# Channel-wise multi-head cross-attention with residual and per-sample normalisation

A Trainium2 kernel in raw Bass, and a series of changes to it. Each change is traced through the code, then its result is given.

The kernel handles 32 batches as a software pipeline in which step t works on batches t to t - 5 at lags 0 to 5, unrolled by four, with the first and last steps traced as plain Python and the middle in a `Fori` loop. Scalar and Vector split the context into a rounded part and a remainder, PE builds the Gram matrix from them, and further small products give the scores, the softmax and one folded 128 x 128 matrix that is applied to `x`. Vector, PE and Pool then form mean, variance, gain and shift, Scalar writes the normalised tile into `out_sb`, and SP loads `x` and the context and stores the result. Some small tiles alternate by step parity, the large ones have four slots, and PSUM holds `g_ps`, `ps_ps`, `rm_ps` and `st_ps` in one bank each and `o_ps` in four. All order between engines comes from counting semaphores, most of them raised once or twice per batch.

## The reference

~~~python
import numpy as np
import jax
import jax.numpy as jnp
def _softmax(x, axis=-1):
    return jax.nn.softmax(x, axis=axis)
def _gelu(x):
    return jax.nn.gelu(x, approximate=True)
def _silu(x):
    return jax.nn.silu(x)
def _sigmoid(x):
    return jax.nn.sigmoid(x)
def _layernorm(x, axis=-1, eps=1e-05):
    m = jnp.mean(x, axis=axis, keepdims=True)
    v = jnp.var(x, axis=axis, keepdims=True)
    return (x - m) / jnp.sqrt(v + eps)
def _scatter_add(tgt, idx, src, axis=0):
    return tgt.at[idx].add(src)
def _segment_sum(src, seg, n):
    return jax.ops.segment_sum(src, seg, n)
kernel_name = 'mk_xattn_seq_d1_seqx_r4_5ea32c'
def setup_inputs(seed: int=0):
    np.random.seed(seed)
    _w = jnp.asarray
    def _rec_inputs():
        import jax
        import jax.numpy as jnp
        _rk = jax.random.key(seed)
        x = -0.000125 + 0.9999 * jax.random.normal(jax.random.fold_in(_rk, 1), (32, 128, 1024), jnp.float32)
        _lenS = 128 - jax.random.randint(jax.random.fold_in(_rk, 7), (32,), 0, max(1, 128 // 4) + 1, jnp.int32)
        _lenS2 = 128 - jax.random.randint(jax.random.fold_in(_rk, 8), (32,), 0, max(1, 128 // 4) + 1, jnp.int32)
        _ctx_4096P = jax.random.normal(jax.random.fold_in(_rk, 11), (32, 16, 1024), jnp.float32)
        _ctx_4096c = jax.random.dirichlet(jax.random.fold_in(_rk, 511), 0.3 * jnp.ones((16,), jnp.float32), (32, 128))
        _ctx_4096t = jnp.einsum('bsk,bkd->bsd', _ctx_4096c, _ctx_4096P)
        _ctx_4096t = _ctx_4096t * jax.lax.rsqrt(jnp.mean(jnp.square(_ctx_4096t)) + 1e-12) * 0.953939
        ctx_4096 = -1.52775e-05 + 0.999936 * (_ctx_4096t + 0.3 * jax.random.normal(jax.random.fold_in(_rk, 611), (32, 128, 1024), jnp.float32))
        return (x, ctx_4096)
    x, ctx_4096 = _rec_inputs()
    def _L0_xattn_setup():
        import jax, jax.numpy as jnp
        import numpy as np
        NUM_HEADS = 8
        EPS = 1e-05
        def _conv1x1(W, b, t):
            return jnp.einsum('oc,bcl->bol', W, t) + b[None, :, None]
        key = jax.random.key(seed)
        ks = jax.random.split(key, 12)
        B, C, E, L = (16, 128, 128, 1024)
        s = lambda k, shape, sc=1.0: jax.random.normal(k, shape, dtype=jnp.float32) * sc
        return {'x': s(ks[0], (B, E, L)), 'y': s(ks[1], (B, C, L)), 'Wq': s(ks[2], (E, C), 0.02), 'bq': jnp.zeros((E,), jnp.float32), 'Wk': s(ks[3], (E, C), 0.02), 'bk': jnp.zeros((E,), jnp.float32), 'Wv': s(ks[4], (E, E), 0.02), 'bv': jnp.zeros((E,), jnp.float32), 'Wo': s(ks[5], (E, E), 0.02), 'bo': jnp.zeros((E,), jnp.float32), 'gn_w': jnp.ones((E,), jnp.float32), 'gn_b': jnp.zeros((E,), jnp.float32)}
    _L0_xattn_all = _L0_xattn_setup()
    _L0_xattn_in = {k: v for k, v in _L0_xattn_all.items() if k in ('Wq', 'bq', 'Wk', 'bk', 'Wv', 'bv', 'Wo', 'bo', 'gn_w', 'gn_b')}
    del _L0_xattn_all
    return {'x': x, 'ctx_4096': ctx_4096, 'L0_xattn_Wq': _L0_xattn_in['Wq'], 'L0_xattn_bq': _L0_xattn_in['bq'], 'L0_xattn_Wk': _L0_xattn_in['Wk'], 'L0_xattn_bk': _L0_xattn_in['bk'], 'L0_xattn_Wv': _L0_xattn_in['Wv'], 'L0_xattn_bv': _L0_xattn_in['bv'], 'L0_xattn_Wo': _L0_xattn_in['Wo'], 'L0_xattn_bo': _L0_xattn_in['bo'], 'L0_xattn_gn_w': _L0_xattn_in['gn_w'], 'L0_xattn_gn_b': _L0_xattn_in['gn_b']}
def reference(x, ctx_4096, L0_xattn_Wq, L0_xattn_bq, L0_xattn_Wk, L0_xattn_bk, L0_xattn_Wv, L0_xattn_bv, L0_xattn_Wo, L0_xattn_bo, L0_xattn_gn_w, L0_xattn_gn_b):
    import jax
    import jax.numpy as jnp
    def _L0_xattn_ref(x, y, Wq, bq, Wk, bk, Wv, bv, Wo, bo, gn_w, gn_b):
        import jax, jax.numpy as jnp
        import numpy as np
        NUM_HEADS = 8
        EPS = 1e-05
        def _conv1x1(W, b, t):
            return jnp.einsum('oc,bcl->bol', W, t) + b[None, :, None]
        B, E, Lx = x.shape
        H = NUM_HEADS
        Dh = E // H
        q = _conv1x1(Wq, bq, y).reshape(B, H, Dh, -1)
        k = _conv1x1(Wk, bk, y).reshape(B, H, Dh, -1)
        v = _conv1x1(Wv, bv, x).reshape(B, H, Dh, Lx)
        scores = jnp.einsum('bhdl,bhel->bhde', q, k) / jnp.sqrt(jnp.float32(E))
        attn = jax.nn.softmax(scores, axis=-1)
        out = jnp.einsum('bhde,bhel->bhdl', attn, v).reshape(B, E, Lx)
        o = _conv1x1(Wo, bo, out) + x
        mu = jnp.mean(o, axis=(1, 2), keepdims=True)
        var = jnp.var(o, axis=(1, 2), keepdims=True)
        o_hat = (o - mu) * jax.lax.rsqrt(var + EPS)
        return o_hat * gn_w[None, :, None] + gn_b[None, :, None]
    x = _L0_xattn_ref(x, ctx_4096, L0_xattn_Wq, L0_xattn_bq, L0_xattn_Wk, L0_xattn_bk, L0_xattn_Wv, L0_xattn_bv, L0_xattn_Wo, L0_xattn_bo, L0_xattn_gn_w, L0_xattn_gn_b)
    return x
_drawn_inputs = setup_inputs
def setup_inputs(seed=0):
    import zlib
    import numpy as np
    out = dict(_drawn_inputs(seed))
    spreads = {'L0_xattn_bq': (0.0, 0.575),
     'L0_xattn_bk': (0.0, 0.575),
     'L0_xattn_bv': (0.0, 0.678),
     'L0_xattn_bo': (0.0, 0.1),
     'L0_xattn_gn_w': (1.0, 0.2),
     'L0_xattn_gn_b': (0.0, 0.1)}
    factors = {'ctx_4096': 4.089, 'L0_xattn_Wq': 2.903, 'L0_xattn_Wk': 2.724}
    for name, (base, spread) in spreads.items():
        noise = np.random.default_rng([zlib.crc32(name.encode()), seed]).standard_normal(out[name].shape)
        drawn = base * np.exp(spread * noise) if base else spread * noise
        out[name] = jnp.asarray(drawn.astype(out[name].dtype))
    for name, factor in factors.items():
        out[name] = (out[name] * factor).astype(out[name].dtype)
    return out
~~~

## The kernel

This version passes the check below.

~~~python
from contextlib import ExitStack
import concourse.bass as bass
from concourse import mybir
ALU = mybir.AluOpType
ACT = mybir.ActivationFunctionType
F32 = mybir.dt.float32
F32R = mybir.dt.float32r
HEADS = 8
EPS = 1e-5
OFF_HEAD = 1e30
UNROLL = 4
N_CONST = 2
LAGS = 5
def xattn_groupnorm_kernel(nc, x, yT, weights, biases, columns, out):
    B, E, L = x.shape
    C = yT.shape[2]
    P = 128
    assert E == P and C == P and L % (4 * P) == 0 and B % UNROLL == 0
    DH = E // HEADS
    CH = L // P
    HALF = L // 2
    HCH = CH // 2
    HL = 2 * C + 2
    SCALE = float(E) ** -0.5
    with ExitStack() as ctx:
        def sb(name, shape, dt=F32):
            return ctx.enter_context(nc.sbuf_tensor(name, shape, dt))
        def ps(name, shape, dt=F32):
            return ctx.enter_context(nc.psum_tensor(name, shape, dt))
        def sem(name):
            return ctx.enter_context(nc.semaphore(name))
        y_sb = sb("y_sb", [P, UNROLL, CH, C])
        x_sb = sb("x_sb", [P, UNROLL, L])
        out_sb = sb("out_sb", [P, UNROLL, L])
        hl_sb = sb("hl_sb", [P, UNROLL, CH, HL], F32R)
        lsum4 = sb("lsum4", [P, CH // 2, C])
        lsum2 = sb("lsum2", [P, CH // 4, C])
        lsum = sb("lsum", [P, 2, C], F32R)
        b2_sb = sb("b2_sb", [P, C], F32R)
        g_sb = sb("g_sb", [P, C])
        s_sb = sb("s_sb", [P, 1])
        p_sb = sb("p_sb", [P, E])
        sbk_sb = sb("sbk_sb", [P, E])
        sc_sb = sb("sc_sb", [P, E])
        a_sb = sb("a_sb", [P, E])
        r_sb = sb("r_sb", [P, E])
        m_sb = sb("m_sb", [P, 2, E + 1])
        smin = sb("smin", [P, 2])
        zsum = sb("zsum", [P, 2])
        zinv = sb("zinv", [P, 2])
        bn = sb("bn", [P, 2, 2, 6])
        mv = sb("mv", [P, 2, 2])
        mrow = sb("mrow", [P, 2])
        dev = sb("dev", [P, 2])
        vrow = sb("vrow", [P, 2])
        veps = sb("veps", [P, 2])
        rstd = sb("rstd", [P, 2])
        nshift = sb("nshift", [P, 2])
        gain = sb("gain", [P, 2])
        shift = sb("shift", [P, 2])
        w_in = sb("w_in", [P, 4, P])
        wkT, woT, wv = w_in[:, 1, :], w_in[:, 2, :], w_in[:, 3, :]
        wqT = sb("wqT", [P, P])
        ident = sb("ident", [P, P + 1])
        ident_r = sb("ident_r", [P, P], F32R)
        onesn = sb("onesn", [P, P])
        ones_r = sb("ones_r", [P, 2], F32R)
        mask = sb("mask", [P, HEADS, DH])
        rows = sb("rows", [P, 2, E])
        bqB = sb("bqB", [P, E])
        bq_col = sb("bq_col", [P, 1])
        k0 = sb("k0", [P, E])
        cols = sb("cols", [P, 6])
        bkB = rows[:, 1, :]
        bq_raw, bv, bo, gn_w, gn_b = cols[:, 0:1], cols[:, 2:3], cols[:, 3:4], cols[:, 4:5], cols[:, 5:6]
        nhalf = sb("nhalf", [P, 1])
        warm = sb("warm", [P, 1])
        g_ps = ps("g_ps", [P, 512])
        ps_ps = ps("ps_ps", [P, 4, P])
        rm_ps = ps("rm_ps", [P, 512])
        st_ps = ps("st_ps", [P, 512])
        o_ps = ps("o_ps", [P, 2, L])
        p_ps, sc_ps, r_ps, m_ps = ps_ps[:, 0, :], ps_ps[:, 1, :], rm_ps[:, 0:P], rm_ps[:, 256:256 + E + 1]
        mu_ps, var_ps, s_ps = st_ps[:, 0:1], st_ps[:, 8:9], g_ps[:, 2 * C:2 * C + 1]
        y_in = [sem(f"y_in{k}") for k in range(UNROLL)]
        x_in = [sem(f"x_in{k}") for k in range(UNROLL)]
        out_done = [sem(f"out_done{k}") for k in range(UNROLL)]
        w_loaded = sem("w_loaded")
        c_loaded = sem("c_loaded")
        const_pool = sem("const_pool")
        const_dve = sem("const_dve")
        h_ready = sem("h_ready")
        l_ready = sem("l_ready")
        lsum4_ready = sem("lsum4_ready")
        lsum2_ready = sem("lsum2_ready")
        lsum_ready = sem("lsum_ready")
        hl_ready = sem("hl_ready")
        b2_copied = sem("b2_copied")
        g_ready = sem("g_ready")
        g_copied = sem("g_copied")
        s_copied = sem("s_copied")
        p_ready = sem("p_ready")
        p_copied = sem("p_copied")
        sbk_ready = sem("sbk_ready")
        sc_ready = sem("sc_ready")
        smin_ready = sem("smin_ready")
        exp_done = sem("exp_done")
        zinv_ready = sem("zinv_ready")
        a_ready = sem("a_ready")
        r_ready = sem("r_ready")
        r_copied = sem("r_copied")
        m_ready = sem("m_ready")
        m_copied = sem("m_copied")
        o_ready = sem("o_ready")
        bn_done = sem("bn_done")
        mv_ready = sem("mv_ready")
        mrow_ready = sem("mrow_ready")
        mu_ready = sem("mu_ready")
        dev_ready = sem("dev_ready")
        vrow_ready = sem("vrow_ready")
        var_ready = sem("var_ready")
        veps_ready = sem("veps_ready")
        rstd_ready = sem("rstd_ready")
        nshift_ready = sem("nshift_ready")
        gain_ready = sem("gain_ready")
        affine_ready = sem("affine_ready")
        normed = sem("normed")
        def has(t, lag):
            return not isinstance(t, int) or 0 <= t - lag < B
        def exists(t, lag):
            return not isinstance(t, int) or t - lag >= 0
        def late(t):
            return isinstance(t, int) and t > B
        def slot_count(t0, k, lag):
            return t0 * (16 // UNROLL) + 16 * ((k - lag) // UNROLL + 1)
        def pipeline(eng, step, begin=0, first=2 * UNROLL, end=B):
            for t in range(begin, first):
                step(t - t % UNROLL, t % UNROLL)
            with eng.Fori(first, end - UNROLL + 1, UNROLL) as t0:
                for k in range(UNROLL):
                    step(t0, k)
            for t in range(end, B + LAGS):
                step(t - t % UNROLL, t % UNROLL)
        def batch(dram, b):
            return dram[bass.ds(b, 1)].rearrange("a p l -> p (a l)")
        def batch_y(b):
            return yT[bass.ds(b, 1)].rearrange("a (p j) c -> p (a j c)", p=P)
        def y_slot(k):
            return y_sb[:, k, :, :].rearrange("p j c -> p (j c)")
        block = ctx.enter_context(nc.Block())
        @block.sync
        def _(sp):
            for k in range(UNROLL):
                sp.dma_start(y_slot(k), batch_y(k)).then_inc(y_in[k], 16)
            for k in range(UNROLL):
                sp.dma_start(x_sb[:, k, :], batch(x, k)).then_inc(x_in[k], 16)
            def step(t0, k):
                t = t0 + k
                if has(t + UNROLL - 1, 0) and exists(t, 1):
                    ky = (k - 1) % UNROLL
                    sp.wait_ge(l_ready, t * 2)
                    sp.dma_start(y_slot(ky), batch_y(t + UNROLL - 1)).then_inc(y_in[ky], 16)
                if has(t, 0) and exists(t, 4):
                    sp.wait_ge(o_ready, (t - (UNROLL - 1)) * 2)
                    sp.dma_start(x_sb[:, k, :], batch(x, t)).then_inc(x_in[k], 16)
                if has(t, 5):
                    ko = (k - 5) % UNROLL
                    sp.wait_ge(normed, t - 4)
                    sp.dma_start(batch(out, t - 5), out_sb[:, ko, :]).then_inc(out_done[ko], 16)
            pipeline(sp, step, end=B - UNROLL)
            for k in range(UNROLL):
                sp.wait_ge(out_done[k], 16 * (B // UNROLL))
        @block.gpsimd
        def _(pool):
            nc.gpsimd.memset(nhalf[:, :], -0.5).then_inc(const_pool, 1)
            nc.gpsimd.memset(ident[:, 0:P], 0.0).then_inc(const_pool, 1)
            nc.gpsimd.memset(mask[:, :, :], 0.0).then_inc(const_pool, 1)
            pool.wait_ge(const_pool, 3)
            nc.gpsimd.affine_select(out=ident[:, 0:P], in_=ident[:, 0:P], compare_op=ALU.not_equal, fill=1.0,
                                    base=0, pattern=[[-1, P]], channel_multiplier=1).then_inc(const_pool, 1)
            nc.gpsimd.affine_select(out=mask[:, :, :], in_=mask[:, :, :], compare_op=ALU.is_ge, fill=OFF_HEAD,
                                    base=0, pattern=[[-DH, HEADS], [0, DH]], channel_multiplier=1).then_inc(const_pool, 1)
            pool.wait_ge(const_pool, 5)
            nc.gpsimd.affine_select(out=mask[:, :, :], in_=mask[:, :, :], compare_op=ALU.is_ge, fill=OFF_HEAD,
                                    base=DH - 1, pattern=[[DH, HEADS], [0, DH]], channel_multiplier=-1).then_inc(const_pool, 1)
            def step(t0, k):
                t = t0 + k
                h = k % 2
                h1 = 1 - h
                if has(t, 5):
                    pool.wait_ge(dev_ready, t - 4)
                    nc.gpsimd.tensor_tensor(nshift[:, h1:h1 + 1], dev[:, h1:h1 + 1], mv[:, h1, 0:1],
                                            ALU.subtract).then_inc(nshift_ready, 1)
                    pool.wait_ge(veps_ready, t - 4)
                    nc.gpsimd.tensor_tensor(rstd[:, h1:h1 + 1], veps[:, h1:h1 + 1], nhalf[:, :], ALU.pow).then_inc(rstd_ready, 1)
                    pool.wait_ge(rstd_ready, t - 4)
                    nc.gpsimd.tensor_tensor(gain[:, h1:h1 + 1], rstd[:, h1:h1 + 1], gn_w, ALU.mult).then_inc(gain_ready, 1)
                    pool.wait_ge(c_loaded, 16 * N_CONST)
                    pool.wait_ge(nshift_ready, t - 4)
                    pool.wait_ge(gain_ready, t - 4)
                    nc.gpsimd.tensor_scalar(shift[:, h1:h1 + 1], nshift[:, h1:h1 + 1], gain[:, h1:h1 + 1], gn_b,
                                            ALU.mult, ALU.add).then_inc(affine_ready, 1)
                if has(t, 1):
                    low = hl_sb[:, (k - 1) % UNROLL, :, C:2 * C].bitcast(F32)
                    pool.wait_ge(l_ready, t * 2)
                    if exists(t, 2):
                        pool.wait_ge(lsum2_ready, t - 1)
                    nc.gpsimd.tensor_tensor(lsum4[:, :, :], low[:, 0:HCH, :], low[:, HCH:CH, :],
                                            ALU.add).then_inc(lsum4_ready, 1)
                    pool.wait_ge(lsum4_ready, t)
                    if exists(t, 2):
                        pool.wait_ge(lsum_ready, t - 1)
                    nc.gpsimd.tensor_tensor(lsum2[:, :, :], lsum4[:, 0:HCH // 2, :], lsum4[:, HCH // 2:HCH, :],
                                            ALU.add).then_inc(lsum2_ready, 1)
                    pool.wait_ge(lsum2_ready, t)
                    if exists(t, 3):
                        pool.wait_ge(g_ready, t - 2)
                    nc.gpsimd.tensor_tensor(lsum[:, h1, :], lsum2[:, 0, :], lsum2[:, 1, :], ALU.add).then_inc(lsum_ready, 1)
            pool.wait_ge(c_loaded, 16 * N_CONST)
            pipeline(pool, step)
        @block.scalar
        def _(act):
            act.wait_ge(const_pool, 1)
            nc.scalar.activation(warm[:, :], nhalf[:, :], ACT.Exp)
            act.dma_start(rows[:, :, :].rearrange("p v e -> p (v e)"),
                          biases.rearrange("(a v) e -> a (v e)", a=1).broadcast_to([P, 2 * E])).then_inc(c_loaded, 16)
            act.dma_start(cols[:, :], columns).then_inc(c_loaded, 16)
            act.dma_start(w_in[:, :, :].rearrange("p w c -> p (w c)"), weights).then_inc(w_loaded, 16)
            def step(t0, k):
                t = t0 + k
                h = k % 2
                h1 = 1 - h
                if has(t, 3):
                    act.wait_ge(smin_ready, t - 2)
                    nc.scalar.activation(a_sb[:, :], sc_sb[:, :], ACT.Exp, bias=smin[:, h1:h1 + 1], scale=-1.0,
                                         accum_out=zsum[:, h1:h1 + 1]).then_inc(exp_done, 1)
                def round_half(half):
                    chunks = slice(half * HCH, (half + 1) * HCH)
                    nc.scalar.copy(hl_sb[:, k, chunks, 0:C], y_sb[:, k, chunks, :]).then_inc(h_ready, 1)
                if has(t, 0):
                    act.wait_ge(y_in[k], slot_count(t0, k, 0))
                    if exists(t, 4):
                        act.wait_ge(g_ready, t - 3)
                    round_half(0)
                if has(t, 2):
                    if isinstance(t, int) and t == 2:
                        act.wait_ge(c_loaded, 16 * N_CONST)
                    act.wait_ge(s_copied, t - 1)
                    nc.scalar.mul(sbk_sb[:, :], bkB, s_sb[:, :]).then_inc(sbk_ready, 1)
                if has(t, 3):
                    act.wait_ge(r_ready, t - 2)
                    nc.scalar.copy(r_sb[:, :], r_ps).then_inc(r_copied, 1)
                if has(t, 5):
                    ko = (k - 5) % UNROLL
                    act.wait_ge(affine_ready, t - 4)
                    if exists(t, 9):
                        act.wait_ge(out_done[ko], slot_count(t0, k, 9))
                    nc.scalar.activation(out_sb[:, ko, :], o_ps[:, h1, :], ACT.Identity,
                                         bias=shift[:, h1:h1 + 1], scale=gain[:, h1:h1 + 1]).then_inc(normed, 1)
                if has(t, 1):
                    act.wait_ge(hl_ready, t)
                    nc.scalar.copy(b2_sb[:, :], g_ps[:, C:2 * C]).then_inc(b2_copied, 1)
                if has(t, 0):
                    round_half(1)
            pipeline(act, step, first=3 * UNROLL)
        @block.vector
        def _(dve):
            nc.vector.memset(onesn[:, :], 1.0 / E).then_inc(const_dve, 1)
            nc.vector.memset(ones_r[:, :].bitcast(F32), 1.0).then_inc(const_dve, 1)
            nc.vector.memset(hl_sb[:, :, :, 2 * C:HL].bitcast(F32), 1.0).then_inc(const_dve, 1)
            dve.wait_ge(const_pool, 6)
            nc.vector.tensor_copy(ident_r[:, :], ident[:, 0:P]).then_inc(const_dve, 1)
            def value(v):
                return v if isinstance(v, int) else dve.to_reg(v)
            def step(t0, k):
                t = t0 + k
                h = k % 2
                h1 = 1 - h
                if has(t, 4):
                    dve.wait_ge(m_ready, t - 3)
                    nc.vector.tensor_tensor(m_sb[:, h, :], m_ps, ident[:, :], ALU.add).then_inc(m_copied, 1)
                if has(t, 5):
                    dve.wait_ge(mu_ready, t - 4)
                    nc.vector.tensor_tensor(dev[:, h1:h1 + 1], mrow[:, h1:h1 + 1], mu_ps, ALU.subtract).then_inc(dev_ready, 1)
                    dve.wait_ge(dev_ready, t - 4)
                    nc.vector.scalar_tensor_tensor(out=vrow[:, h1:h1 + 1], in0=dev[:, h1:h1 + 1], scalar=dev[:, h1:h1 + 1],
                                                   in1=mv[:, h1, 1:2], op0=ALU.mult, op1=ALU.add).then_inc(vrow_ready, 1)
                if has(t, 3):
                    done = value(t - 2)
                    dve.wait_ge(const_dve, 9)
                    dve.wait_ge(sc_ready, done)
                    nc.vector.tensor_tensor_reduce(out=sc_sb[:, :], in0=sc_ps, in1=k0[:, :], scale=1.0,
                                                   scalar=3e38, op0=ALU.add, op1=ALU.min,
                                                   accum_out=smin[:, h1:h1 + 1]).then_inc(smin_ready, 1)
                def rest_half(b, half):
                    ky = (k + b) % UNROLL
                    chunks = slice(half * HCH, (half + 1) * HCH)
                    dve.wait_ge(h_ready, (t + b) * 2 + 1 + half)
                    nc.vector.tensor_tensor(hl_sb[:, ky, chunks, C:2 * C], y_sb[:, ky, chunks, :],
                                            hl_sb[:, ky, chunks, 0:C].bitcast(F32), ALU.subtract).then_inc(l_ready, 1)
                if has(t, 1):
                    rest_half(-1, 1)
                def inverse_sums():
                    dve.wait_ge(exp_done, t - 2)
                    nc.vector.reciprocal(zinv[:, h1:h1 + 1], zsum[:, h1:h1 + 1]).then_inc(zinv_ready, 1)
                def variance():
                    dve.wait_ge(var_ready, t - 4)
                    nc.vector.tensor_scalar(veps[:, h1:h1 + 1], var_ps, EPS, None, ALU.add).then_inc(veps_ready, 1)
                def gram():
                    dve.wait_ge(g_ready, t - 1)
                    nc.vector.tensor_tensor(g_sb[:, :], g_ps[:, 0:C], b2_sb[:, :].bitcast(F32), ALU.add).then_inc(g_copied, 1)
                    nc.vector.tensor_copy(s_sb[:, :], s_ps).then_inc(s_copied, 1)
                def statistics():
                    dve.wait_ge(o_ready, (t - 4) * 2 + 1)
                    nc.vector.bn_stats(bn[:, h, 0, :], o_ps[:, h, 0:HALF])
                    dve.wait_ge(o_ready, (t - 3) * 2)
                    nc.vector.bn_stats(bn[:, h, 1, :], o_ps[:, h, HALF:L]).then_inc(bn_done, 1)
                def query_product():
                    dve.wait_ge(s_copied, t - 1)
                    dve.wait_ge(p_ready, t - 1)
                    nc.vector.scalar_tensor_tensor(out=p_sb[:, :], in0=bqB[:, :], scalar=s_sb[:, :],
                                                   in1=p_ps, op0=ALU.mult, op1=ALU.add).then_inc(p_copied, 1)
                if has(t, 5) and late(t):
                    variance()
                if has(t, 3):
                    inverse_sums()
                if has(t, 5) and not late(t):
                    variance()
                if has(t, 3):
                    dve.wait_ge(zinv_ready, t - 2)
                    nc.vector.tensor_scalar(a_sb[:, :], a_sb[:, :], zinv[:, h1:h1 + 1], None, ALU.mult).then_inc(a_ready, 1)
                if has(t, 2):
                    gram()
                if has(t, 2) and late(t):
                    query_product()
                if has(t, 4):
                    statistics()
                if has(t, 2) and not late(t):
                    query_product()
                if has(t, 4):
                    done = value(t - 3)
                    dve.wait_ge(c_loaded, 16 * N_CONST)
                    dve.wait_ge(bn_done, done)
                    nc.vector.bn_aggr(mv[:, h, :], bn[:, h, :, :].rearrange("p a b -> p (a b)")).then_inc(mv_ready, 1)
                    dve.wait_ge(mv_ready, t - 3)
                    nc.vector.tensor_tensor(mrow[:, h:h + 1], m_sb[:, h, E:E + 1], mv[:, h, 0:1],
                                            ALU.add).then_inc(mrow_ready, 1)
                if has(t, 0):
                    rest_half(0, 0)
            step(0, 0)
            step(0, 1)
            dve.wait_ge(w_loaded, 16)
            nc.vector.tensor_scalar(wqT[:, :], w_in[:, 0, :], -SCALE, None, ALU.mult).then_inc(const_dve, 1)
            dve.wait_ge(c_loaded, 16 * N_CONST)
            nc.vector.tensor_scalar(bqB[:, :], rows[:, 0, :], -SCALE, None, ALU.mult).then_inc(const_dve, 1)
            nc.vector.tensor_scalar(bq_col[:, :], bq_raw, -SCALE * L, None, ALU.mult).then_inc(const_dve, 1)
            nc.vector.tensor_copy(ident[:, P:P + 1], bo).then_inc(const_dve, 1)
            dve.wait_ge(const_dve, 8)
            nc.vector.scalar_tensor_tensor(out=k0[:, :], in0=bkB, scalar=bq_col[:, :],
                                           in1=mask[:, :, :].rearrange("p h d -> p (h d)"),
                                           op0=ALU.mult, op1=ALU.add).then_inc(const_dve, 1)
            pipeline(dve, step, begin=2)
        @block.tensor
        def _(pe):
            pe.wait_ge(const_dve, 4)
            def product(dst, lhsT, rhs, start=True, stop=True, **more):
                return nc.tensor.matmul(dst, lhsT, rhs, start=start, stop=stop, **more)
            def step(t0, k):
                t = t0 + k
                h = k % 2
                h1 = 1 - h
                def products_of_x(half):
                    cols_of = slice(half * HALF, (half + 1) * HALF)
                    product(o_ps[:, h, cols_of], m_sb[:, h, 0:E], x_sb[:, k, cols_of]).then_inc(o_ready, 1)
                def variance():
                    pe.wait_ge(vrow_ready, t - 4)
                    product(var_ps, onesn[:, :], vrow[:, h1:h1 + 1]).then_inc(var_ready, 1)
                def query_product():
                    pe.wait_ge(g_copied, t - 1)
                    if exists(t, 3):
                        pe.wait_ge(smin_ready, t - 2)
                    product(p_ps, g_sb[:, :], wqT[:, :]).then_inc(p_ready, 1)
                def softmax_product():
                    pe.wait_ge(a_ready, t - 2)
                    if exists(t, 4):
                        pe.wait_ge(m_copied, t - 3)
                    product(r_ps, a_sb[:, :], woT).then_inc(r_ready, 1)
                def mean():
                    pe.wait_ge(mrow_ready, t - 3)
                    if exists(t, 5):
                        pe.wait_ge(veps_ready, t - 4)
                    product(mu_ps, onesn[:, :], mrow[:, h:h + 1]).then_inc(mu_ready, 1)
                if has(t, 5) and late(t):
                    variance()
                if has(t, 4):
                    pe.wait_ge(m_copied, t - 3)
                    pe.wait_ge(x_in[k], slot_count(t0, k, 4))
                    if exists(t, 6):
                        pe.wait_ge(normed, t - 5)
                    products_of_x(0)
                if has(t, 5) and not late(t):
                    variance()
                if has(t, 2):
                    pe.wait_ge(b2_copied, t - 1)
                    product(g_ps[:, 0:C], b2_sb[:, :], ident_r[:, :], start=False, skip_group_check=True)
                    pe.wait_ge(lsum_ready, t - 1)
                    product(g_ps[:, 2 * C:HL], lsum[:, h, :], ones_r[:, :], start=False,
                            skip_group_check=True).then_inc(g_ready, 1)
                if has(t, 3) and late(t):
                    softmax_product()
                if has(t, 2) and late(t):
                    query_product()
                if has(t, 4):
                    products_of_x(1)
                if has(t, 2) and not late(t):
                    query_product()
                if has(t, 3) and not late(t):
                    softmax_product()
                if has(t, 1):
                    kg = (k - 1) % UNROLL
                    pe.wait_ge(l_ready, t * 2)
                    if exists(t, 2):
                        pe.wait_ge(s_copied, t - 1)
                    for c in range(CH):
                        mm = product(g_ps[:, 0:HL], hl_sb[:, kg, c, 0:C], hl_sb[:, kg, c, :],
                                     start=(c == 0), stop=(c == CH - 1))
                    mm.then_inc(hl_ready, 1)
                if has(t, 3):
                    pe.wait_ge(r_copied, t - 2)
                    product(m_ps[:, 0:E], wv, r_sb[:, :])
                    product(m_ps[:, E:E + 1], r_sb[:, :], bv).then_inc(m_ready, 1)
                if has(t, 4) and not late(t):
                    mean()
                if has(t, 2):
                    pe.wait_ge(p_copied, t - 1)
                    pe.wait_ge(sbk_ready, t - 1)
                    product(sc_ps, p_sb[:, :], wkT, stop=False)
                    product(sc_ps, wqT[:, :], sbk_sb[:, :], start=False).then_inc(sc_ready, 1)
                if has(t, 4) and late(t):
                    mean()
            step(0, 0)
            step(0, 1)
            pe.wait_ge(w_loaded, 16)
            pe.wait_ge(c_loaded, 16 * N_CONST)
            pe.wait_ge(const_dve, 9)
            pipeline(pe, step, begin=2)
_INS = ['x', 'ctx', 'weights', 'biases', 'columns']
_OUTS = [((32, 128, 1024), 'float32')]
def kernel(x, ctx_4096, L0_xattn_Wq, L0_xattn_bq, L0_xattn_Wk, L0_xattn_bk, L0_xattn_Wv, L0_xattn_bv,
           L0_xattn_Wo, L0_xattn_bo, L0_xattn_gn_w, L0_xattn_gn_b):
    import numpy as _np
    import concourse.bacc as _bacc
    from concourse import mybir as _mybir
    from concourse.bass_utils import run_bass_kernel_spmd as _run
    Wq, Wk, Wv, Wo = (_np.asarray(w) for w in (L0_xattn_Wq, L0_xattn_Wk, L0_xattn_Wv, L0_xattn_Wo))
    laid_out = {
        "x": _np.asarray(x),
        "ctx": _np.swapaxes(_np.asarray(ctx_4096), 1, 2),
        "weights": _np.concatenate([Wq.T, Wk.T, Wo.T, Wv], axis=1),
        "biases": _np.stack([_np.asarray(v) for v in (L0_xattn_bq, L0_xattn_bk)]),
        "columns": _np.stack([_np.asarray(v) for v in (L0_xattn_bq, L0_xattn_bk, L0_xattn_bv, L0_xattn_bo,
                                                       L0_xattn_gn_w, L0_xattn_gn_b)], axis=1),
    }
    nc = _bacc.Bacc("TRN2", target_bir_lowering=False, num_devices=1)
    arrays, args = {}, []
    for name in _INS:
        a = _np.ascontiguousarray(laid_out[name])
        arrays[f"in_{name}_dram"] = a
        args.append(nc.dram_tensor(f"in_{name}_dram", a.shape, _mybir.dt.from_np(a.dtype), kind="ExternalInput").ap())
    for i, (shape, dtype) in enumerate(_OUTS):
        dt = _mybir.dt.from_np(_np.dtype(dtype))
        args.append(nc.dram_tensor(f"out_{i}_dram", shape, dt, kind="ExternalOutput").ap())
    xattn_groupnorm_kernel(nc, *args)
    r = _run(nc, [arrays], core_ids=[0])
    got = tuple(r.results[0][f"out_{i}_dram"] for i in range(len(_OUTS)))
    return got[0]
~~~

## The check

Each version is built for the chip and then run in the instruction-level simulator with its race detector on. The run must end, and the outputs must be finite and agree with the reference within bounds. A version can fail by a data race (a PSUM bank conflict among them), a semaphore race, a deadlock, NaN or inf, wrong values, a read of memory that it has not written, or a refusal by the build. The simulator fills memory that was never written with NaN and refuses most reads of bytes that still belong to an earlier tile.

## Change 1, to the kernel above

~~~diff
--- before.py
+++ after.py
@@ -125,12 +125,15 @@
         gain_ready = sem("gain_ready")
         affine_ready = sem("affine_ready")
         normed = sem("normed")
+        normed_dve = sem("normed_dve")
         def has(t, lag):
             return not isinstance(t, int) or 0 <= t - lag < B
         def exists(t, lag):
             return not isinstance(t, int) or t - lag >= 0
         def late(t):
-            return isinstance(t, int) and t > B
+            return isinstance(t, int) and t == B + 2
+        def last(t):
+            return isinstance(t, int) and t == B + LAGS - 1
         def slot_count(t0, k, lag):
             return t0 * (16 // UNROLL) + 16 * ((k - lag) // UNROLL + 1)
         def pipeline(eng, step, begin=0, first=2 * UNROLL, end=B):
@@ -163,13 +166,19 @@
                 if has(t, 0) and exists(t, 4):
                     sp.wait_ge(o_ready, (t - (UNROLL - 1)) * 2)
                     sp.dma_start(x_sb[:, k, :], batch(x, t)).then_inc(x_in[k], 16)
-                if has(t, 5):
+                if last(t):
+                    ko = (k - 5) % UNROLL
+                    for half, done in ((0, normed), (1, normed_dve)):
+                        part = slice(half * HALF, (half + 1) * HALF)
+                        sp.wait_ge(done, B if half == 0 else 1)
+                        sp.dma_start(batch(out, B - 1)[:, part], out_sb[:, ko, part]).then_inc(out_done[ko], 16)
+                elif has(t, 5):
                     ko = (k - 5) % UNROLL
                     sp.wait_ge(normed, t - 4)
                     sp.dma_start(batch(out, t - 5), out_sb[:, ko, :]).then_inc(out_done[ko], 16)
             pipeline(sp, step, end=B - UNROLL)
             for k in range(UNROLL):
-                sp.wait_ge(out_done[k], 16 * (B // UNROLL))
+                sp.wait_ge(out_done[k], 16 * (B // UNROLL + (k == (B - 1) % UNROLL)))
         @block.gpsimd
         def _(pool):
             nc.gpsimd.memset(nhalf[:, :], -0.5).then_inc(const_pool, 1)
@@ -222,10 +231,10 @@
         def _(act):
             act.wait_ge(const_pool, 1)
             nc.scalar.activation(warm[:, :], nhalf[:, :], ACT.Exp)
+            act.dma_start(w_in[:, :, :].rearrange("p w c -> p (w c)"), weights).then_inc(w_loaded, 16)
             act.dma_start(rows[:, :, :].rearrange("p v e -> p (v e)"),
                           biases.rearrange("(a v) e -> a (v e)", a=1).broadcast_to([P, 2 * E])).then_inc(c_loaded, 16)
             act.dma_start(cols[:, :], columns).then_inc(c_loaded, 16)
-            act.dma_start(w_in[:, :, :].rearrange("p w c -> p (w c)"), weights).then_inc(w_loaded, 16)
             def step(t0, k):
                 t = t0 + k
                 h = k % 2
@@ -255,12 +264,16 @@
                     act.wait_ge(affine_ready, t - 4)
                     if exists(t, 9):
                         act.wait_ge(out_done[ko], slot_count(t0, k, 9))
-                    nc.scalar.activation(out_sb[:, ko, :], o_ps[:, h1, :], ACT.Identity,
+                    part = slice(0, HALF if last(t) else L)
+                    nc.scalar.activation(out_sb[:, ko, part], o_ps[:, h1, part], ACT.Identity,
                                          bias=shift[:, h1:h1 + 1], scale=gain[:, h1:h1 + 1]).then_inc(normed, 1)
+                early = isinstance(t, int) and t < 2
+                if has(t, 0) and early:
+                    round_half(1)
                 if has(t, 1):
                     act.wait_ge(hl_ready, t)
                     nc.scalar.copy(b2_sb[:, :], g_ps[:, C:2 * C]).then_inc(b2_copied, 1)
-                if has(t, 0):
+                if has(t, 0) and not early:
                     round_half(1)
             pipeline(act, step, first=3 * UNROLL)
         @block.vector
@@ -331,11 +344,9 @@
                     nc.vector.tensor_scalar(a_sb[:, :], a_sb[:, :], zinv[:, h1:h1 + 1], None, ALU.mult).then_inc(a_ready, 1)
                 if has(t, 2):
                     gram()
-                if has(t, 2) and late(t):
-                    query_product()
                 if has(t, 4):
                     statistics()
-                if has(t, 2) and not late(t):
+                if has(t, 2):
                     query_product()
                 if has(t, 4):
                     done = value(t - 3)
@@ -347,6 +358,12 @@
                                             ALU.add).then_inc(mrow_ready, 1)
                 if has(t, 0):
                     rest_half(0, 0)
+                if last(t):
+                    ko = (k - 5) % UNROLL
+                    dve.wait_ge(affine_ready, B)
+                    dve.wait_ge(out_done[ko], slot_count(t0, k, 9))
+                    nc.vector.tensor_scalar(out_sb[:, ko, HALF:L], o_ps[:, h1, HALF:L], gain[:, h1:h1 + 1],
+                                            shift[:, h1:h1 + 1], ALU.mult, ALU.add).then_inc(normed_dve, 1)
             step(0, 0)
             step(0, 1)
             dve.wait_ge(w_loaded, 16)
@@ -408,11 +425,9 @@
                             skip_group_check=True).then_inc(g_ready, 1)
                 if has(t, 3) and late(t):
                     softmax_product()
-                if has(t, 2) and late(t):
-                    query_product()
                 if has(t, 4):
                     products_of_x(1)
-                if has(t, 2) and not late(t):
+                if has(t, 2):
                     query_product()
                 if has(t, 3) and not late(t):
                     softmax_product()
@@ -429,20 +444,18 @@
                     pe.wait_ge(r_copied, t - 2)
                     product(m_ps[:, 0:E], wv, r_sb[:, :])
                     product(m_ps[:, E:E + 1], r_sb[:, :], bv).then_inc(m_ready, 1)
-                if has(t, 4) and not late(t):
+                if has(t, 4):
                     mean()
                 if has(t, 2):
                     pe.wait_ge(p_copied, t - 1)
                     pe.wait_ge(sbk_ready, t - 1)
                     product(sc_ps, p_sb[:, :], wkT, stop=False)
                     product(sc_ps, wqT[:, :], sbk_sb[:, :], start=False).then_inc(sc_ready, 1)
-                if has(t, 4) and late(t):
-                    mean()
             step(0, 0)
             step(0, 1)
             pe.wait_ge(w_loaded, 16)
             pe.wait_ge(c_loaded, 16 * N_CONST)
-            pe.wait_ge(const_dve, 9)
+            pe.wait_ge(const_dve, 5)
             pipeline(pe, step, begin=2)
 _INS = ['x', 'ctx', 'weights', 'biases', 'columns']
 _OUTS = [((32, 128, 1024), 'float32')]
~~~

The change moves the late reordering to step B + 2, splits the last batch's normalisation and store between Scalar and Vector through normed_dve, reorders the constant loads, and lowers PE's const_dve wait to 5. Two things are to be checked: whether PE's operands are all complete once const_dve reaches 5, and whether out_done[ko] counts in the last step match both half stores and the final wait.

Vector raises `const_dve` to 4 with `onesn`, `ones_r`, the ones columns of `hl_sb` and `ident_r`, and to 5 with `wqT`. Counts 6 to 9 are `bqB`, `bq_col`, the last column of `ident`, and `k0`, which only Vector instructions read. PE's remaining constants `woT`, `wkT`, `wv` and `bv` lie behind `w_loaded` 16 and `c_loaded` 32. Five covers every constant that Vector makes for PE.

The last step is t = 36, so k = 0 and ko = 3, and `slot_count(t0, k, 9)` is 144 - 32 = 112: the seven stores of batches 3 to 27. Scalar and Vector both wait for it and read different banks of `o_ps[:, h1]`. SP stores the halves after `normed` 32 and `normed_dve` 1, giving 112 + 32 = 144, which the final wait names for slot 3. The other slots get eight stores, 128.

Step 34 is now the only late one. There Vector raises `vrow_ready` 30 before waiting for `var_ready` 30, and `a_ready` 32 before `statistics`, which fits PE's order. `mean` has one call for each t from 4 to 35.

Verdict: it passes the check.

Result: the version passed the check.

## Change 2, on top of change 1

~~~diff
--- before.py
+++ after.py
@@ -178,7 +178,7 @@
                     sp.dma_start(batch(out, t - 5), out_sb[:, ko, :]).then_inc(out_done[ko], 16)
             pipeline(sp, step, end=B - UNROLL)
             for k in range(UNROLL):
-                sp.wait_ge(out_done[k], 16 * (B // UNROLL + (k == (B - 1) % UNROLL)))
+                sp.wait_ge(out_done[k], 16 * (B // UNROLL))
         @block.gpsimd
         def _(pool):
             nc.gpsimd.memset(nhalf[:, :], -0.5).then_inc(const_pool, 1)
~~~

The change makes the sync engine's final wait the same for every slot, 16 * (B // UNROLL) on each out_done[k]. Two things are to be checked: whether the final out_done values waited for cover every store issued on each slot, including both halves of the last batch, and whether each half store of out_sb is issued only after its own normed or normed_dve count.

Slot 3 takes whole stores for batches 3, 7, up to 27: seven DMAs, 112 counts. At t = 36 the `last(t)` branch has ko = (0 - 5) % 4 = 3 and issues two half stores, each `.then_inc(out_done[ko], 16)`, so the slot ends at 144. Slots 0 to 2 take eight whole stores and end at 128. The new wait names 16 * (32 // 4) = 128 for all four.

Between the half stores SP waits only for `normed_dve`, never for the first store to land, so both can be in flight on `out_done3`. The Trainium skill's page "DMA: Bandwidth & Descriptors" says that a DMA's 16 counts come from engines finishing independently, and that two DMAs sharing a semaphore can fill each other's count. Either half, or a mixture, can lift 112 to 128.

Each half store does follow its own producer: columns 0 to 511 wait for `normed` 32, columns 512 to 1023 for `normed_dve` 1. The fault is the final wait: 128 identifies neither store, and SP can pass it with 16 counts outstanding, a semaphore race.

Verdict: it fails with a semaphore race.

Result: the version failed with a semaphore race.

~~~text
SemaphoreRace: SP (I-1736) waits for semaphore $111 out_done3 >= 128, which can be met by SP (I-226) (incremented it to 128) and also by SP (I-228) (incremented it to 144): on hardware the wait may pass after either.
~~~

## Change 3, to the kernel above

~~~diff
--- before.py
+++ after.py
@@ -216,16 +216,15 @@
                     if exists(t, 3):
                         pool.wait_ge(g_ready, t - 2)
                     nc.gpsimd.tensor_tensor(lsum[:, h1, :], lsum2[:, 0, :], lsum2[:, 1, :], ALU.add).then_inc(lsum_ready, 1)
-            pool.wait_ge(c_loaded, 16 * N_CONST)
             pipeline(pool, step)
         @block.scalar
         def _(act):
             act.wait_ge(const_pool, 1)
             nc.scalar.activation(warm[:, :], nhalf[:, :], ACT.Exp)
+            act.dma_start(cols[:, :], columns).then_inc(c_loaded, 16)
+            act.dma_start(w_in[:, :, :].rearrange("p w c -> p (w c)"), weights).then_inc(w_loaded, 16)
             act.dma_start(rows[:, :, :].rearrange("p v e -> p (v e)"),
                           biases.rearrange("(a v) e -> a (v e)", a=1).broadcast_to([P, 2 * E])).then_inc(c_loaded, 16)
-            act.dma_start(cols[:, :], columns).then_inc(c_loaded, 16)
-            act.dma_start(w_in[:, :, :].rearrange("p w c -> p (w c)"), weights).then_inc(w_loaded, 16)
             def step(t0, k):
                 t = t0 + k
                 h = k % 2
~~~

The change removes the Pool engine's c_loaded wait before its pipeline and issues the columns load first, then the weights, then the biases. Two things are to be checked: whether Pool's read of gn_w for gain is ordered after the columns load through veps_ready or rstd_ready, and whether each other reader of cols and rows follows the full c_loaded count whatever order the loads finish in.

Pool's `gain` instruction reads `gn_w`, a column of `cols`, first at t = 5, behind `pool.wait_ge(veps_ready, t - 4)` and the `rstd_ready` wait, both for 1. Vector raises `veps_ready` to 1 in its step 5, and Vector ran `dve.wait_ge(c_loaded, 16 * N_CONST)` before `pipeline(dve, step, begin=2)`. Its queue is in order, so a `veps_ready` of 1 exists only after `c_loaded` reached 32. The read of `gn_w` is ordered through that count, and the read of `gn_b` keeps its own `c_loaded` wait before `shift`.

`c_loaded` gets 16 from `rows` and 16 from `cols`; the weights count on `w_loaded`. Every `c_loaded` wait names 32, which needs all counts of both loads, so the finishing order cannot matter. Vector's `bqB`, `bq_col`, `ident` column and `k0` follow its wait. Scalar waits at t = 2 before it reads `bkB`, and PE waits before its pipeline reads `bv`. `wqT` and PE's weights sit behind `w_loaded` 16, the whole of that single load.

Verdict: it passes the check.

Result: the version passed the check.

## Change 4, to the kernel above

~~~diff
--- before.py
+++ after.py
@@ -169,7 +169,7 @@
                     sp.dma_start(batch(out, t - 5), out_sb[:, ko, :]).then_inc(out_done[ko], 16)
             pipeline(sp, step, end=B - UNROLL)
             for k in range(UNROLL):
-                sp.wait_ge(out_done[k], 16 * (B // UNROLL))
+                sp.wait_ge(out_done[k], 16 * (B // UNROLL + (k == (B - 1) % UNROLL)))
         @block.gpsimd
         def _(pool):
             nc.gpsimd.memset(nhalf[:, :], -0.5).then_inc(const_pool, 1)
~~~

The change raises the sync engine's final wait on the last batch's out_done slot by 16 and leaves the other slots' waits as they were. Two things are to be checked: whether each out_done[k] receives enough stores to reach the count its final wait names, and whether the step that stores batch B - 1 adds to the slot (B - 1) % UNROLL.

`out_done[k]` is raised in one place, SP's store under `if has(t, 5):`, one DMA of 16 per step. That condition holds for t = 5 to 36, which is 32 stores over four slots, eight per slot, so each semaphore ends at 128. The new final wait names 128 for slots 0 to 2, and for k = 3 it names 16 * (8 + 1) = 144.

Batch B - 1 = 31 is stored at t = 36, where t0 = 36, k = 0 and ko = (0 - 5) % 4 = 3, which is (B - 1) % UNROLL. The raised wait is on the slot that this step feeds. But the step issues a single DMA of the whole `out_sb[:, ko, :]`, and its 16 is already the eighth of slot 3's stores: batches 3, 7, up to 31.

The final loop stands after `pipeline(sp, step, end=B - UNROLL)`, so SP has no store left to issue, and no other engine raises `out_done`. SP waits for 144 on a semaphore that stops at 128, and the run cannot end: a deadlock.

Verdict: it deadlocks.

Result: the version deadlocked.

~~~text
DeadlockException: Deadlock detected!
simulate(): machine quiescent with 5 timeline(s) still parked — deadlock:
  The program has branches, so an instruction said to be still to come may never run.
  Core 0: SP is stuck at I-1731 (UnconditionalBranch, just after kernel.py:169): out_done3 (Sem111) is 128 and must be >= 144. Everything found on this core that adds to it has run; SP I-226 (DMACopy, kernel.py:169) is the last in program order.
  Core 0: PE is stuck at I-1739 (EventSemaphore, just after kernel.py:367): barrier_Pool_Activation_PE_DVE_SP_release (Sem97) is 0 and must be >= 1. PL I-1746 (EventSemaphore) would add 4, but comes 1 instruction after I-1745, where PL is stuck.
[cut]
~~~

## Change 5, on top of change 1

~~~diff
--- before.py
+++ after.py
@@ -425,9 +425,11 @@
                             skip_group_check=True).then_inc(g_ready, 1)
                 if has(t, 3) and late(t):
                     softmax_product()
+                if has(t, 2) and late(t):
+                    query_product()
                 if has(t, 4):
                     products_of_x(1)
-                if has(t, 2):
+                if has(t, 2) and not late(t):
                     query_product()
                 if has(t, 3) and not late(t):
                     softmax_product()
@@ -444,7 +446,7 @@
                     pe.wait_ge(r_copied, t - 2)
                     product(m_ps[:, 0:E], wv, r_sb[:, :])
                     product(m_ps[:, E:E + 1], r_sb[:, :], bv).then_inc(m_ready, 1)
-                if has(t, 4):
+                if has(t, 4) and not late(t):
                     mean()
                 if has(t, 2):
                     pe.wait_ge(p_copied, t - 1)
~~~

The change gives PE's query_product a late position ahead of products_of_x(1) and limits the call of mean to steps that are not late. Two things are to be checked: whether query_product is still issued once per batch with has(t, 2) and late(t) as defined, and whether mean is issued for every batch so that mu_ready reaches each count the Vector engine waits for.

`late(t)` is true only at t = B + 2 = 34. There `has(t, 2)` tests 0 <= 32 < 32, which is false, so the new early `query_product` never runs. The second call runs for t = 2 to 33, 32 times, at its old position, and `p_ready` is raised once per batch.

`mean` has one call in the step, now `if has(t, 4) and not late(t):`. `has(t, 4)` holds for t = 4 to 35, and t = 34 is excluded, so batch 30 gets no mean. After step 33 `mu_ready` stands at 30, and step 34 adds nothing.

In step 35 Vector reaches `dve.wait_ge(mu_ready, t - 4)`, which needs 31; only after it come `dev` and the instruction that raises `vrow_ready` to 31. PE in step 35 issues `products_of_x(0)` and then `variance()`, which waits for `vrow_ready` 31. PE's next `mean`, the only thing that could bring `mu_ready` to 31, stands behind that wait. Vector waits for PE and PE waits for Vector: a deadlock.

Verdict: it deadlocks.

Result: the version deadlocked.

~~~text
DeadlockException: Deadlock detected!
simulate(): machine quiescent with 21 timeline(s) still parked — deadlock:
  core 0 I-1236: parked on SemWait { wait: SyncWait { sync_type: semaphore, id: 142, ant_name: Some("mu_ready"), wait_mode: sem_ge_imm, wait_value: Some(31), wait_reg: None }, receive_overhead_ns: 7 }
  core 0 I-1238: parked on DeviceAcquire { device: Engine { engine: DVE, component: WAIT_STAGE }, role: OTHER, parts: DeviceParts { mask: 65535, mode: 0 } }
  core 0 I-1240: parked on DeviceAcquire { device: Engine { engine: DVE, component: WAIT_STAGE }, role: OTHER, parts: DeviceParts { mask: 65535, mode: 0 } }
  core 0 I-1242: parked on DeviceAcquire { device: Engine { engine: DVE, component: WAIT_STAGE }, role: OTHER, parts: DeviceParts { mask: 65535, mode: 0 } }
[cut]
~~~

## Change 6, on top of change 1

~~~diff
--- before.py
+++ after.py
@@ -451,11 +451,13 @@
                     pe.wait_ge(sbk_ready, t - 1)
                     product(sc_ps, p_sb[:, :], wkT, stop=False)
                     product(sc_ps, wqT[:, :], sbk_sb[:, :], start=False).then_inc(sc_ready, 1)
+                if has(t, 4) and late(t):
+                    mean()
             step(0, 0)
             step(0, 1)
             pe.wait_ge(w_loaded, 16)
             pe.wait_ge(c_loaded, 16 * N_CONST)
-            pe.wait_ge(const_dve, 5)
+            pe.wait_ge(const_dve, 9)
             pipeline(pe, step, begin=2)
 _INS = ['x', 'ctx', 'weights', 'biases', 'columns']
 _OUTS = [((32, 128, 1024), 'float32')]
~~~

The change adds a late-step call of mean after PE's score products and raises PE's const_dve wait before its pipeline from 5 to 9. Two things are to be checked: whether mu_ps is written and mu_ready raised exactly once per batch before dev reads it, and whether the Vector engine can bring const_dve to 9 without waiting on PE's later steps.

The version it starts from calls `mean()` under a plain `if has(t, 4):`, and that call stays. The new call fires at t = 34, the only late step, where `has(t, 4)` is true for batch 30. `has(t, 2)` is false there, so the two means follow each other directly. Each writes `mu_ps` and adds one: `mu_ready` goes to 31, then 32.

Vector in step 35 waits for `mu_ready` 31 and reads `mu_ps` for `dev`. The first mean satisfies that. The second waits only for `mrow_ready` 31 and `veps_ready` 30, both already reached, so nothing keeps its write away from Vector's read. The Trainium skill's page "PSUM — Partial Sum Buffer" says that two engines on one bank and quadrant collide; an equal value does not help. Step 36's wait for 32 is also met one mean too early, but step 35 comes first.

The `const_dve` wait holds: Vector's steps 0 and 1 need only `h_ready` 1 to 3 from Scalar, and counts 5 to 9 need only the loads and Vector's own count of 8. The doubled mean is a data race on `st_ps`.

Verdict: it fails with a data race.

Result: the version failed with a data race.

~~~text
PsumBankConflict: PSUM bank conflict (core 0): DVE READ(st_ps) and the earlier PE WRITE(st_ps) both use PSUM bank 3, partitions 0-31, and nothing orders them: the earlier instruction is PE instruction #636 and engine DVE is only synchronized with PE instructions through #635. Two engines may not access one 2048-byte PSUM bank within the same 32-partition quadrant at the same time, reads included and whether or not their bytes overlap (here partitions 0-127 on PE and 0-127 on DVE): the bank is one single-ported RAM per partition and the hardware does not arbitrate. On trn2 the NEFF runs to completion and NRT reports TRAINIUM_NC_ERROR_TYPE_PSUM_COLLISION (NRT_EXEC_COMPLETED_WITH_ERR, code 1004), a colliding read can return corrupted data and a colliding Activation or DVE write is mostly dropped; measured for every pairing of a PE write, an Activation read or write and a DVE read or write in one block, clean across quadrants and across banks. Order the two with a semaphore wait, or put them on different banks. (neuron-cc's scheduler fences such pairs, in a pass concourse does not run; Tile serializes the accesses to each PSUM bank.)
[cut]
~~~

## Change 7, on top of change 1

~~~diff
--- before.py
+++ after.py
@@ -11,6 +11,8 @@
 UNROLL = 4
 N_CONST = 2
 LAGS = 5
+WARM_UP = 12
+FILL = [3, 2, 4, 3, 0, 0]
 def xattn_groupnorm_kernel(nc, x, yT, weights, biases, columns, out):
     B, E, L = x.shape
     C = yT.shape[2]
@@ -134,6 +136,8 @@
             return isinstance(t, int) and t == B + 2
         def last(t):
             return isinstance(t, int) and t == B + LAGS - 1
+        def first_steps(t, which):
+            return isinstance(t, int) and t == which
         def slot_count(t0, k, lag):
             return t0 * (16 // UNROLL) + 16 * ((k - lag) // UNROLL + 1)
         def pipeline(eng, step, begin=0, first=2 * UNROLL, end=B):
@@ -196,6 +200,8 @@
                 t = t0 + k
                 h = k % 2
                 h1 = 1 - h
+                if isinstance(t, int) and t == 5:
+                    pool.wait_ge(c_loaded, 16 * N_CONST)
                 if has(t, 5):
                     pool.wait_ge(dev_ready, t - 4)
                     nc.gpsimd.tensor_tensor(nshift[:, h1:h1 + 1], dev[:, h1:h1 + 1], mv[:, h1, 0:1],
@@ -225,16 +231,15 @@
                     if exists(t, 3):
                         pool.wait_ge(g_ready, t - 2)
                     nc.gpsimd.tensor_tensor(lsum[:, h1, :], lsum2[:, 0, :], lsum2[:, 1, :], ALU.add).then_inc(lsum_ready, 1)
-            pool.wait_ge(c_loaded, 16 * N_CONST)
             pipeline(pool, step)
         @block.scalar
         def _(act):
             act.wait_ge(const_pool, 1)
             nc.scalar.activation(warm[:, :], nhalf[:, :], ACT.Exp)
+            act.dma_start(cols[:, :], columns).then_inc(c_loaded, 16)
             act.dma_start(w_in[:, :, :].rearrange("p w c -> p (w c)"), weights).then_inc(w_loaded, 16)
             act.dma_start(rows[:, :, :].rearrange("p v e -> p (v e)"),
                           biases.rearrange("(a v) e -> a (v e)", a=1).broadcast_to([P, 2 * E])).then_inc(c_loaded, 16)
-            act.dma_start(cols[:, :], columns).then_inc(c_loaded, 16)
             def step(t0, k):
                 t = t0 + k
                 h = k % 2
@@ -289,9 +294,11 @@
                 t = t0 + k
                 h = k % 2
                 h1 = 1 - h
-                if has(t, 4):
-                    dve.wait_ge(m_ready, t - 3)
-                    nc.vector.tensor_tensor(m_sb[:, h, :], m_ps, ident[:, :], ALU.add).then_inc(m_copied, 1)
+                def folded_matrix(b):
+                    dve.wait_ge(m_ready, t + b + 1)
+                    nc.vector.tensor_tensor(m_sb[:, (h + b) % 2, :], m_ps, ident[:, :], ALU.add).then_inc(m_copied, 1)
+                if has(t, 4) and not (isinstance(t, int) and t == B + 3):
+                    folded_matrix(-4)
                 if has(t, 5):
                     dve.wait_ge(mu_ready, t - 4)
                     nc.vector.tensor_tensor(dev[:, h1:h1 + 1], mrow[:, h1:h1 + 1], mu_ps, ALU.subtract).then_inc(dev_ready, 1)
@@ -326,6 +333,8 @@
                 def statistics():
                     dve.wait_ge(o_ready, (t - 4) * 2 + 1)
                     nc.vector.bn_stats(bn[:, h, 0, :], o_ps[:, h, 0:HALF])
+                    if late(t):
+                        folded_matrix(-3)
                     dve.wait_ge(o_ready, (t - 3) * 2)
                     nc.vector.bn_stats(bn[:, h, 1, :], o_ps[:, h, HALF:L]).then_inc(bn_done, 1)
                 def query_product():
@@ -379,9 +388,14 @@
             pipeline(dve, step, begin=2)
         @block.tensor
         def _(pe):
-            pe.wait_ge(const_dve, 4)
             def product(dst, lhsT, rhs, start=True, stop=True, **more):
                 return nc.tensor.matmul(dst, lhsT, rhs, start=start, stop=stop, **more)
+            def keep_busy(count):
+                for _ in range(count):
+                    product(o_ps[:, 1, 0:P], onesn[:, :], onesn[:, :])
+            pe.wait_ge(const_dve, 1)
+            keep_busy(WARM_UP)
+            pe.wait_ge(const_dve, 4)
             def step(t0, k):
                 t = t0 + k
                 h = k % 2
@@ -420,9 +434,15 @@
                 if has(t, 2):
                     pe.wait_ge(b2_copied, t - 1)
                     product(g_ps[:, 0:C], b2_sb[:, :], ident_r[:, :], start=False, skip_group_check=True)
+                    if first_steps(t, 2):
+                        keep_busy(FILL[1])
                     pe.wait_ge(lsum_ready, t - 1)
                     product(g_ps[:, 2 * C:HL], lsum[:, h, :], ones_r[:, :], start=False,
                             skip_group_check=True).then_inc(g_ready, 1)
+                if first_steps(t, 2):
+                    keep_busy(FILL[2])
+                if first_steps(t, 3):
+                    keep_busy(FILL[3])
                 if has(t, 3) and late(t):
                     softmax_product()
                 if has(t, 4):
@@ -440,6 +460,8 @@
                         mm = product(g_ps[:, 0:HL], hl_sb[:, kg, c, 0:C], hl_sb[:, kg, c, :],
                                      start=(c == 0), stop=(c == CH - 1))
                     mm.then_inc(hl_ready, 1)
+                if first_steps(t, 1):
+                    keep_busy(FILL[0])
                 if has(t, 3):
                     pe.wait_ge(r_copied, t - 2)
                     product(m_ps[:, 0:E], wv, r_sb[:, :])
@@ -451,6 +473,10 @@
                     pe.wait_ge(sbk_ready, t - 1)
                     product(sc_ps, p_sb[:, :], wkT, stop=False)
                     product(sc_ps, wqT[:, :], sbk_sb[:, :], start=False).then_inc(sc_ready, 1)
+                if first_steps(t, 2):
+                    keep_busy(FILL[4])
+                if first_steps(t, 3):
+                    keep_busy(FILL[5])
             step(0, 0)
             step(0, 1)
             pe.wait_ge(w_loaded, 16)
~~~

The change adds filler matmuls into o_ps, folds the last batch's matrix one step earlier inside statistics, moves Pool's c_loaded wait to step 5, and reorders the constant loads. Two things are to be checked: whether filler writes to o_ps[:, 1, 0:P] precede every product kept there, and whether folded_matrix(-3) gets its m_ready without a circular wait and overwrites m_sb only after its earlier readers.

`keep_busy` writes only `o_ps[:, 1, 0:P]`: 12 times before step 0, then 3, 6 and 3 times in steps 1 to 3; `FILL[4]` and `FILL[5]` are 0. Kept products reach `o_ps[:, 1]` first at step 5, with `start=True`. Matmuls complete in program order, and that half's first reader waits for `o_ready` 3. The step 1 fillers and the first two of step 2 fall inside an accumulation into `g_ps`, but the Trainium skill's page "PSUM — Partial Sum Buffer" limits what a starting matmul clears to its own bank.

At step 34 `folded_matrix(-3)` waits for `m_ready` 32. Vector has by then raised `m_copied` 31 and `a_ready` 32, all that `softmax_product` needs; Scalar's `r_copied` 32 then releases the products into `m_ps`. `mean`, needing Vector's later `mrow_ready` 31, stands behind them, so no circle forms.

The target is `m_sb[:, 1, :]`. PE's reads of it in step 33 ended at `o_ready` 60, which Vector awaited in that step; Vector's own read ended before `mu_ready` 30, awaited for `dev`. Step 35 skips its copy, so `m_copied` ends at 32. Pool's wait at t = 5 precedes its first `gn_w` read.

Verdict: it passes the check.

Result: the version passed the check.

## Change 8, on top of change 7

~~~diff
--- before.py
+++ after.py
@@ -466,22 +466,20 @@
                     pe.wait_ge(r_copied, t - 2)
                     product(m_ps[:, 0:E], wv, r_sb[:, :])
                     product(m_ps[:, E:E + 1], r_sb[:, :], bv).then_inc(m_ready, 1)
-                if has(t, 4):
+                if has(t, 4) and not late(t):
                     mean()
                 if has(t, 2):
                     pe.wait_ge(p_copied, t - 1)
                     pe.wait_ge(sbk_ready, t - 1)
                     product(sc_ps, p_sb[:, :], wkT, stop=False)
                     product(sc_ps, wqT[:, :], sbk_sb[:, :], start=False).then_inc(sc_ready, 1)
-                if first_steps(t, 2):
-                    keep_busy(FILL[4])
-                if first_steps(t, 3):
-                    keep_busy(FILL[5])
+                if has(t, 4) and late(t):
+                    mean()
             step(0, 0)
             step(0, 1)
             pe.wait_ge(w_loaded, 16)
             pe.wait_ge(c_loaded, 16 * N_CONST)
-            pe.wait_ge(const_dve, 5)
+            pe.wait_ge(const_dve, 9)
             pipeline(pe, step, begin=2)
 _INS = ['x', 'ctx', 'weights', 'biases', 'columns']
 _OUTS = [((32, 128, 1024), 'float32')]
~~~

The change gives mean a late position after PE's score products, removes the keep_busy calls for FILL[4] and FILL[5], and raises PE's const_dve wait to 9. Two things are to be checked: whether the two guarded calls issue mean exactly once per batch, in an order the Vector engine's waits allow, and whether const_dve reaches 9 without needing PE past its first two steps.

`late(t)` holds only at t = 34 and `has(t, 4)` at t = 4 to 35. The guards `not late(t)` and `late(t)` are complementary, so `mean` runs 31 times at the first position and once at the second: 32 calls, `mu_ready` 1 to 32. At t = 34 `has(t, 2)` is false, so no score product lies between the two positions.

That mean waits for `mrow_ready` 31 and `veps_ready` 30, which Vector raises in step 34 after waiting for `var_ready` 30, `o_ready` 61 and 62 and `m_ready` 32. PE issues the matmuls behind all of these earlier in the same step. Vector needs `mu_ready` 31 only in step 35. The removed `keep_busy` calls had counts of 0.

PE's wait for `const_dve` 9 stands after its steps 0 and 1. Vector's steps 0 and 1 wait for `h_ready` 1, 2 and 3, which Scalar raises before its first `hl_ready` wait. Counts 5 to 9 then need `w_loaded` 16, `c_loaded` 32 and Vector's own count of 8. None of them needs PE, so the wait is met.

Verdict: it passes the check.

Result: the version passed the check.

## Change 9, to the kernel above

~~~diff
--- before.py
+++ after.py
@@ -408,11 +408,9 @@
                             skip_group_check=True).then_inc(g_ready, 1)
                 if has(t, 3) and late(t):
                     softmax_product()
-                if has(t, 2) and late(t):
-                    query_product()
                 if has(t, 4):
                     products_of_x(1)
-                if has(t, 2) and not late(t):
+                if has(t, 2):
                     query_product()
                 if has(t, 3) and not late(t):
                     softmax_product()
@@ -429,7 +427,7 @@
                     pe.wait_ge(r_copied, t - 2)
                     product(m_ps[:, 0:E], wv, r_sb[:, :])
                     product(m_ps[:, E:E + 1], r_sb[:, :], bv).then_inc(m_ready, 1)
-                if has(t, 4) and not late(t):
+                if has(t, 4):
                     mean()
                 if has(t, 2):
                     pe.wait_ge(p_copied, t - 1)
~~~

The change issues PE's query_product after products_of_x(1) in every step and drops the late condition from the first call of mean. Two things are to be checked: whether the Vector engine's late query_product, placed before statistics, can get p_ready from the new PE order, and whether the calls of mean in step raise mu_ready and write mu_ps once per batch.

Here `late(t)` is t > B, and batch 31's `query_product` falls at t = 33. PE issues it after `softmax_product` and `products_of_x(1)`; the first waits for `a_ready` 31 and for `m_copied` 30, which PE awaited earlier in the step, the second for nothing. Vector raises `smin_ready` 31, `a_ready` 31 and, in `gram`, `g_copied` 32 before its own late `query_product` waits for `p_ready` 32. PE's product therefore runs and that wait is met.

`mean` now has the call `if has(t, 4):`, while `if has(t, 4) and late(t):` still ends the step. At t = 33, 34 and 35 both fire. Steps 4 to 32 bring `mu_ready` to 29; the first call at t = 33 makes it 30, two score products follow, and the second call writes `mu_ps` again.

Vector in step 34 waits for `mu_ready` 30 and reads `mu_ps` for `dev`. The first call meets that count. The second waits for `mrow_ready` 30 and `veps_ready` 29, already reached, and no line orders it against Vector's read. Both touch the one bank of `st_ps` on all 128 partitions: a data race, met first at this pair.

Verdict: it fails with a data race.

Result: the version failed with a data race.

~~~text
PsumBankConflict: PSUM bank conflict (core 0): DVE READ(st_ps) and the earlier PE WRITE(st_ps) both use PSUM bank 3, partitions 0-31, and nothing orders them: the earlier instruction is PE instruction #629 and engine DVE is only synchronized with PE instructions through #626. Two engines may not access one 2048-byte PSUM bank within the same 32-partition quadrant at the same time, reads included and whether or not their bytes overlap (here partitions 0-127 on PE and 0-127 on DVE): the bank is one single-ported RAM per partition and the hardware does not arbitrate. On trn2 the NEFF runs to completion and NRT reports TRAINIUM_NC_ERROR_TYPE_PSUM_COLLISION (NRT_EXEC_COMPLETED_WITH_ERR, code 1004), a colliding read can return corrupted data and a colliding Activation or DVE write is mostly dropped; measured for every pairing of a PE write, an Activation read or write and a DVE read or write in one block, clean across quadrants and across banks. Order the two with a semaphore wait, or put them on different banks. (neuron-cc's scheduler fences such pairs, in a pass concourse does not run; Tile serializes the accesses to each PSUM bank.)
[cut]
~~~
